# A change to a kernel

A Trainium2 kernel in raw Bass for eight cores. Each change is traced through the code before it is run; then its result is given, and at the end why.

## The inputs

From the reference program:

~~~python
kernel_name = 'mk_seq_postln_d1_jaxref_1024_4cdcf6'
def setup_inputs(seed: int = 0):
    np.random.seed(seed)
    _w = jnp.asarray
    def _L0_attn_setup():
        import jax, jax.numpy as jnp
        import numpy as np
        D_MODEL = 1024
        N_HEADS = 16
        def get_freqs(seq, n_dim):
            inv = 1.0 / 10000.0 ** (jnp.arange(0, n_dim, 2, dtype=jnp.float32) / n_dim)
            pos = jnp.arange(seq, dtype=jnp.float32)
            return pos[:, None] * inv[None, :]
        def rope(x, freq):
            xf = x.astype(jnp.float32)
            x1 = xf[..., 0::2]
            x2 = xf[..., 1::2]
            cos = jnp.cos(freq)[None, :, None, :]
            sin = jnp.sin(freq)[None, :, None, :]
            r1 = x1 * cos - x2 * sin
            r2 = x1 * sin + x2 * cos
            out = jnp.stack([r1, r2], axis=-1).reshape(x.shape)
            return out.astype(x.dtype)
        key = jax.random.key(seed)
        k1, k2, k3, k4, k5 = jax.random.split(key, 5)
        batch, seq = (2, 2048)
        x = jax.random.normal(k1, (batch, seq, D_MODEL), dtype=jnp.float16)
        scale = jnp.float16(0.02)
        qw = jax.random.normal(k2, (D_MODEL, D_MODEL), dtype=jnp.float16) * scale
        kw = jax.random.normal(k3, (D_MODEL, D_MODEL), dtype=jnp.float16) * scale
        vw = jax.random.normal(k4, (D_MODEL, D_MODEL), dtype=jnp.float16) * scale
        ow = jax.random.normal(k5, (D_MODEL, D_MODEL), dtype=jnp.float16) * scale
        return {'x': x, 'qw': qw, 'kw': kw, 'vw': vw, 'ow': ow}
    _L0_attn_in = _L0_attn_setup()
    def _L0_ffn_setup():
        import jax, jax.numpy as jnp
        import numpy as np
        H = 1024
        I = 4096
        E = 4
        LN_EPS = 1e-12
        def _layer_norm(x, gamma, beta, eps=LN_EPS):
            mu = jnp.mean(x, axis=-1, keepdims=True)
            var = jnp.mean(jnp.square(x - mu), axis=-1, keepdims=True)
            return (x - mu) * jax.lax.rsqrt(var + eps) * gamma + beta
        key = jax.random.key(seed)
        ks = jax.random.split(key, 8)
        B, S = (4, 512)
        scale = 0.02
        return {'hidden_states': jax.random.normal(ks[0], (B, S, H), jnp.float32), 'W_router': jax.random.normal(ks[1], (H, E), jnp.float32) * scale, 'W1': jax.random.normal(ks[2], (E, H, I), jnp.float32) * scale, 'b1': jax.random.normal(ks[3], (E, I), jnp.float32) * scale, 'Wo': jax.random.normal(ks[4], (I, H), jnp.float32) * scale, 'bo': jax.random.normal(ks[5], (H,), jnp.float32) * scale, 'ln_gamma': jnp.ones((H,), jnp.float32), 'ln_beta': jnp.zeros((H,), jnp.float32)}
    _L0_ffn_in = _L0_ffn_setup()
    _d = {
        "L0_attn_x": _L0_attn_in["x"],
        "L0_attn_qw": _L0_attn_in["qw"],
        "L0_attn_kw": _L0_attn_in["kw"],
        "L0_attn_vw": _L0_attn_in["vw"],
        "L0_attn_ow": _L0_attn_in["ow"],
        "L0_ffn_W_router": _L0_ffn_in["W_router"],
        "L0_ffn_W1": _L0_ffn_in["W1"],
        "L0_ffn_b1": _L0_ffn_in["b1"],
        "L0_ffn_Wo": _L0_ffn_in["Wo"],
        "L0_ffn_bo": _L0_ffn_in["bo"],
        "L0_ffn_ln_gamma": _L0_ffn_in["ln_gamma"],
        "L0_ffn_ln_beta": _L0_ffn_in["ln_beta"],
    }
    _x0 = _d["L0_attn_x"]
    _d["L0_attn_x"] = jax.random.normal(jax.random.fold_in(jax.random.key(seed), 1), (16, 2048, 1024), dtype=_x0.dtype)
    del _x0
    return _d
~~~

## The kernel

This version passes the check below. Parts that the changes do not touch are left out, as marked.

~~~python
import numpy as np
import concourse.bass as bass
import concourse.mybir as mybir
from concourse.bass_utils import run_bass_kernel_spmd
F32 = mybir.dt.float32
F16 = mybir.dt.float16
I32 = mybir.dt.int32
U8 = mybir.dt.uint8
AF = mybir.ActivationFunctionType
ALU = mybir.AluOpType
AX = mybir.AxisListType
D = 1024
S = 2048
# ... lines 14 to 16 left out
NH = 16
NCH = 8
TG = 512
NTG = S // TG
NP = NH // 2
NGR = NTG * NP
NE = 4
DFF = 4096
NIC = DFF // 128
# ... lines 26 to 29 left out
NBIG = 16
NSMALL = 3
NB = NBIG + NSMALL
NST = 2 * NBIG + NSMALL
# ... lines 34 to 40 left out
        self.nc, self.base, self.at, self.hi = nc, base, lo, hi
    def alloc(self, name, shape, dtype):
        per_part = int(np.prod(shape[1:])) * mybir.dt.size(dtype)
        h = self.nc.alloc_sbuf_tensor_at(name, list(shape), dtype, offset=self.base + self.at)
        self.at += (per_part + 31) // 32 * 32
        assert self.at <= self.hi, (name, self.at, self.hi)
        return h
def build():
# ... lines 49 to 66 left out
    gd_d = nc.dram_tensor("gd", [NST, 128, NIC, 2, 128], F16, kind="Internal").ap()
# ... lines 68 to 84 left out
    for name, v in parts:
        v = np.broadcast_to(np.asarray(v, np.float32), (128, np.asarray(v).shape[-1]))
        KO[name] = (sum(c.shape[1] for c in cols), v.shape[1])
# ... lines 88 to 94 left out
    RP = Region(nc, base, 0, FREE0)
    attc_s = RP.alloc("attc", [128, 640], F16)
    id16_s, id64_s, mskt_s, mskq_s, ones_s = (attc_s[:, 128 * i:128 * i + 128] for i in range(5))
    id32_s = RP.alloc("id32", [128, 128], F32)
    vec_s = RP.alloc("vecs", [128, 32], F32)
    eps5_s = RP.alloc("eps5", [128, 1], F32)
    eps12_s = RP.alloc("eps12", [128, 1], F32)
# ... lines 102 to 108 stand in the diff
    RA = Region(nc, base, FREE0, E0)
    qT_s = [RA.alloc(f"qT{p}", [128, S], F16) for p in range(NP)]
    kT_s = [RA.alloc(f"kT{p}", [128, S], F16) for p in range(NP)]
    vp_s = RA.alloc("vp", [128, 12 * 1040], F16)
# ... lines 113 to 121 left out
    xts_s += [RX.alloc(f"xts{i}", [128, NCH * TG], F16) for i in range(1, NTG)]
# ... lines 123 to 126 left out
    RE = Region(nc, base, E0, E1)
# ... lines 128 to 132 left out
    RE = Region(nc, base, E1, CAP)
    raw_s = [RE.alloc(f"raw{i}", [65, 1024], F32) for i in range(3)]
# ... lines 135 to 140 left out
    xrow_s = [RE.alloc(f"xrow{i}", [128, D], F16) for i in range(2)]
    z_s = [RE.alloc(f"z{i}", [128, D], F32) for i in range(2)]
# ... lines 143 to 189 left out
    RW = Region(nc, base, X0, X1)
    woh_s = RW.alloc("woh", [128, NIC * D], F16)
    wol_s = RW.alloc("wol", [128, NIC * D], F16)
    y_s = [RW.alloc(f"y{i}", [128, D], F32) for i in range(2)]
    sq16_s = RW.alloc("sq16", [128, D], F16)
    gt_s = [nc.alloc_sbuf_tensor_at(f"gt{i}", [128, NIC * 256], F16,
# ... lines 196 to 200 left out
    PA = nc.alloc_psum_tensor("PA", [128, 2048], F32)
    PB = nc.alloc_psum_tensor("PB", [128, 1024], F32)
    PC = nc.alloc_psum_tensor("PC", [128, 1024], F32)
    def sem(name):
        return nc.alloc_semaphore(name=f"sem_{name}")
# ... lines 206 to 208 left out
    d_ow, d_wv = sem("d_ow"), sem("d_wv")
    d_wqk = [sem(f"d_wqk{i}") for i in range(2)]
    d_ro = [sem(f"d_ro{i}") for i in range(2)]
    d_xrow = [sem(f"d_xrow{i}") for i in range(2)]
    d_su, d_sl, d_rs, d_bc = sem("d_su"), sem("d_sl"), sem("d_rs"), sem("d_bc")
    d_x1st = [sem(f"d_x1st{i}") for i in range(2)]
# ... lines 215 to 218 left out
    d_gst = [sem(f"d_gst{i}") for i in range(3)]
    d_gt = [[sem(f"d_gt{i}_{q}") for q in range(4)] for i in range(2)]
    d_tail, d_bo = sem("d_tail"), sem("d_bo")
    d_out = [sem(f"d_out{i}") for i in range(2)]
    k_eps = sem("k_eps")
    proj_t, rope_rd, rope_v = sem("proj_t"), sem("rope_rd"), sem("rope_v")
    vproj_t, vev_s, vf_k, vone_v = sem("vproj_t"), sem("vev_s"), sem("vf_k"), sem("vone_v")
    mx_t, mx_v, negc_v, crow_t, crow_k = (sem("mx_t"), sem("mx_v"), sem("negc_v"), sem("crow_t"),
                                          sem("crow_k"))
    sc_t, exp_s, hi_s, lo_p, pv_t = (
        sem("sc_t"), sem("exp_s"), sem("hi_s"), sem("lo_p"), sem("pv_t"))
    raw_k, rc_v, mul_p, ath_p, atl_p = (sem("raw_k"), sem("rc_v"), sem("mul_p"), sem("ath_p"),
                                        sem("atl_p"))
    ow_t, z_v, ms_s, var_v, rt_s, x1_v = (sem("ow_t"), sem("z_v"), sem("ms_s"), sem("var_v"),
                                          sem("rt_s"), sem("x1_v"))
    lg_v, oh_v, rank_t, bin_v, rh_v, id_t, id_v = (
        sem("lg_v"), sem("oh_v"), sem("rank_t"), sem("bin_v"), sem("rh_v"), sem("id_t"),
        sem("id_v"))
# ... lines 237 to 243 stand in the diff
        sem("ovar_v"), sem("ort_s"), sem("out_v"))
    from concourse.bass_core_rust import IndirectOffsetOnAxis
    def group(s, g):
        return s * NGR + g
    def n_units(g):
        return 4 * (g // NP) + 4
    def unit0(s, g):
        qg, p = g // NP, g % NP
        return s * 320 + NP * 2 * qg * (qg + 1) + p * n_units(g)
    def unit_cols(g, kt):
        return max(0, kt - 4 * (g // NP)) * 128
    def split(n):
        return n % 4 != 3
    def splits(n):
        return n + 1 - (n + 1) // 4
    def split_unit(a):
        return a // 3 * 4 + a % 3
    def v_tile(kt):
        k, v = (splits(kt) - 1, vp_s) if split(kt) else (kt // 4, vf_s)
# ... lines 263 to 284 stand in the diff
        return kc_s[:, o:o + n]
    def bin_tiles(b):
        return [2 * b, 2 * b + 1] if b < NBIG else [NBIG + b]
    def bin_cols(b):
        return (256 * b, 256) if b < NBIG else (256 * NBIG + 128 * (b - NBIG), 128)
    NG = NIC * NB
    def sync_prog(E):
# ... lines 292 to 397 left out
        for i in range(2):
            E.wait_ge(d_x1st[i], 16 * 8 * NSEQ)
        E.wait_ge(ow_t, 16 * NSEQ)
        E.wait_ge(z_v, 16 * NSEQ)
# ... lines 402 to 409 left out
        for t in range(NT):
            if t >= 4:
                E.wait_ge(lg_v, t - 3)
            E.dma_start(out=xr_s[t % 4][:],
# ... lines 414 to 431 stand in the diff
                            ).then_inc(d_gt[st % 2][q], 16)
        for k in range(NIC):
            if k < 2:
                E.wait_ge(sll_v, 2 * (NIC * 4 - 1 + k))
# ... lines 436 to 449 stand in the diff
            n = unit0(s, g) + kt
            if split(n):
                a = splits(n) - 1
                c0 = unit_cols(g, kt)
                E.wait_ge(exp_s, n + 1)
                E.wait_ge(hi_s, a + 1)
                if a >= 3:
                    E.wait_ge(pv_t, split_unit(a - 3) + 1)
                E.tensor_tensor(both(elo_s[a % 3])[:, :, c0:512], both(e32_s[a % 3])[:, :, c0:512],
                                both(ehi_s[a % 3])[:, :, c0:512], ALU.subtract).then_inc(lo_p, 1)
        def normalize(s, g, step):
            G, p = group(s, g), g % NP
            raw = raw_s[G % 3]
# ... lines 463 to 513 left out
        for ic in range(NIC):
# ... lines 515 to 520 left out
        E.dma_start(out=bo_s[:], in_=bo_d).then_inc(d_bo, 16)
# ... lines 522 to 529 left out
        for st in range(NST):
# ... lines 531 to 547 left out
    def tensor_prog(E):
        E.wait_ge(d_const, 16 * 2)
        def qk_task(s, qd, w, tg):
            u = s * 32 + qd * 8 + w * 4 + tg
            ps = PA[:, (u % 2) * 1024:(u % 2) * 1024 + 1024]
# ... lines 553 to 558 left out
            for dc in range(NCH):
                rhs = xts_s[tg][:, dc * TG:(dc + 1) * TG]
                for eo in range(2):
                    mm = E.matmul(ps[:, eo * 512:(eo + 1) * 512],
                                  wqk_s[qd % 2][w][:, dc * 256 + eo * 128:dc * 256 + eo * 128 + 128],
                                  rhs, start=(dc == 0), stop=(dc == NCH - 1))
            mm.then_inc(proj_t, 1)
        def v_task(s, half, tt):
            u = s * 32 + half * 16 + tt
            ps = PB[:, (u % 2) * 512:(u % 2) * 512 + 512]
            if tt == 0:
                E.wait_ge(d_wv, 16 * (2 * s + half + 1))
            if u >= 2:
                E.wait_ge(vev_s, u - 1)
            for dc in range(NCH):
                c = dc * TG + tt % 4 * 128
                mm = E.matmul(ps, xts_s[tt // 4][:, c:c + 128],
                              wv_s[:, dc * 512:(dc + 1) * 512],
# ... lines 577 to 599 stand in the diff
            if G:
                E.wait_ge(crow_k, 2 * G)
            for h in range(2):
                for j in range(4):
                    mm = E.matmul(PB[96:97, 512 * h + 128 * j:512 * h + 128 * j + 128],
                                  negc_s[:, 4 * h + j:4 * h + j + 1], id16_s,
                                  start=True, stop=True)
            mm.then_inc(crow_t, 1)
        def scores(s, g, kt):
            G, qg, p = group(s, g), g // NP, g % NP
            n = unit0(s, g) + kt
            c0 = unit_cols(g, kt)
            ps = PA[:, (n % 2) * 1024:(n % 2) * 1024 + 1024]
            if n >= 2:
                E.wait_ge(exp_s, n - 1)
                if split(n - 2):
                    E.wait_ge(hi_s, splits(n - 2))
            if kt == 0:
                E.wait_ge(crow_k, 2 * (G + 1))
            for h in range(2):
                r = slice(64 * h, 64 * h + 64)
                E.matmul(ps[:, h * 512 + c0:h * 512 + 512], kT_s[p][r, kt * 128:(kt + 1) * 128],
                         qT_s[p][r, qg * 512 + c0:qg * 512 + 512], start=True, stop=False,
                         tile_position=(64 * h, 0))
            for h in range(2):
                mm = E.matmul(ps[:, h * 512 + c0:h * 512 + 512], ones_s[64 * h:64 * h + 1, :],
                              crow_s[G % 3][64 * h:64 * h + 1, c0:512], start=False,
                              stop=(kt < 4 * qg), tile_position=(64 * h, 0))
            if kt >= 4 * qg:
                for h in range(2):
                    mm = E.matmul(ps[:, h * 512 + c0:h * 512 + c0 + 128], id64_s, mskt_s,
                                  start=False, stop=True)
            mm.then_inc(sc_t, 1)
        def values(s, g, kt):
# ... lines 634 to 636 left out
            if kt == 0 and G:
                E.wait_ge(raw_k, G)
            if split(n):
                a = splits(n) - 1
                E.wait_ge(hi_s, a + 1)
                parts = (ehi_s[a % 3], elo_s[a % 3])
            else:
                E.wait_ge(exp_s, n + 1)
                parts = (ef_s[n // 4 % 2],)
            for lo, src in enumerate(parts):
                if lo:
                    E.wait_ge(lo_p, splits(n))
                for h in range(2):
                    v0 = 65 * (2 * p + h)
                    mm = E.matmul(PB[0:65, h * 512 + c0:h * 512 + 512], v_tile(kt)[:, v0:v0 + 65],
# ... lines 652 to 659 stand in the diff
        def output_part(tt, ps, pairs):
            for c in pairs:
                for lo in range(2):
                    at = (atlo_s if lo else athi_s)[c][:, tt * 128:(tt + 1) * 128]
                    for jg in range(2):
                        mm = E.matmul(ps[:, jg * 512:(jg + 1) * 512], at,
# ... lines 666 to 699 stand in the diff
                E.wait_ge(raw_k, NGR * s)
            for qd in range(4):
                for w in range(2):
                    for tg in range(NTG):
# ... lines 704 to 707 left out
            E.wait_ge(vone_v, s + 1)
            for w in range(2):
                E.wait_ge(d_ro[w], 16 * 32 * (s + 1))
            for g in range(2):
# ... lines 712 to 732 stand in the diff
        E.matmul(PA[:, 0:128], tri_s[:, 0:128], ohh_s[:], start=True, stop=True)
        E.matmul(PA[:, 512:640], tri_s[:, 128:256], ohh_s[:], start=True,
                 stop=True).then_inc(rank_t, 1)
        E.wait_ge(rh_v, 1)
        for t in range(NT):
            mm = E.matmul(PB[:, 0:2 * NST], ohl_s[:, t * 128:(t + 1) * 128],
                          rh_s[:, t * 2 * NST:(t + 1) * 2 * NST],
                          start=(t == 0), stop=(t == NT - 1))
        mm.then_inc(id_t, 1)
        E.wait_ge(id_v, 1)
        def bin_transposes(b):
            for st in bin_tiles(b):
                PX = (PB, PC)[st % 2]
# ... lines 746 to 748 left out
                for c in range(NCH):
                    mm = E.transpose(PX[:, c * 128:(c + 1) * 128],
# ... lines 751 to 758 left out
        for ic in range(NIC):
# ... lines 760 to 762 left out
            for b in range(NB):
# ... lines 764 to 772 left out
                ps = PA[:, (G % 4) * 512:(G % 4) * 512 + n]
# ... lines 774 to 776 left out
                for dc in range(NCH):
# ... lines 778 to 781 left out
                    E.matmul(ps, wh, xh, start=(dc == 0), stop=False)
                    E.matmul(ps, wh, xl, start=False, stop=False)
                    mm = E.matmul(ps, wl, xh, start=False, stop=(dc == NCH - 1))
                mm.then_inc(ff_t, 1)
                low = E.get_value_cache()
                for k in range(16):
                    a = nc.lookup_mloc(w1t_s[ip][k]).addr + 254
                    E.free_register(low.lookup(off * 2 + a).val)
                E.free_register(low.lookup(off * 2).val)
# ... lines 791 to 817 stand in the diff
        def exps(s, g, kt):
            n = unit0(s, g) + kt
            c0 = unit_cols(g, kt)
            ps = both(PA[:, (n % 2) * 1024:(n % 2) * 1024 + 1024])[:, :, c0:512]
            E.wait_ge(sc_t, n + 1)
            if split(n):
                a = splits(n) - 1
                if a >= 3:
                    E.wait_ge(lo_p, a - 2)
                E.activation(both(e32_s[a % 3])[:, :, c0:512], ps, AF.Exp,
                             scale=SCALE).then_inc(exp_s, 1)
                if a >= 3:
                    E.wait_ge(pv_t, split_unit(a - 3) + 1)
                E.activation(both(ehi_s[a % 3])[:, :, c0:512], ps, AF.Exp,
                             scale=SCALE).then_inc(hi_s, 1)
            else:
                if n >= 8:
# ... lines 835 to 846 stand in the diff
            for h in range(2):
                E.activation(crow_s[G % 3][64 * h:64 * h + 1, :],
                             PB[96:97, 512 * h:512 * h + 512], AF.Copy).then_inc(crow_k, 1)
        def layer_norm(s, k, tt):
            t = s * 16 + k * 4 + tt
            E.wait_ge(z_v, t + 1)
            E.activation(sq16a_s[:], z_s[t % 2][:], AF.Square, accum_out=vec_s[:, 10:11])
            E.mul(vec_s[:, 1:2], vec_s[:, 8:9], 1.0 / D)
            E.drain()
            E.square(vec_s[:, 2:3], vec_s[:, 1:2]).then_inc(ms_s, 1)
            E.wait_ge(var_v, t + 1)
            E.activation(vec_s[:, 4:5], vec_s[:, 3:4], AF.Sqrt, bias=eps5_s[:]).then_inc(rt_s, 1)
        for s in range(NSEQ):
            if s > 0:
                E.wait_ge(pv_t, 320 * s)
            for half in range(2):
                for tt in range(16):
                    u = s * 32 + half * 16 + tt
                    E.wait_ge(vproj_t, u + 1)
                    home = v_tile(tt)[:, half * 520:half * 520 + 520].rearrange(
                        "p (h c) -> p h c", c=65)[:, :, 0:64]
                    ps = PB[:, (u % 2) * 512:(u % 2) * 512 + 512]
                    if split(tt):
                        E.activation(home, ps.rearrange("p (h c) -> p h c", c=64),
                                     AF.Copy).then_inc(vev_s, 1)
                    else:
                        st = vst_s[u // 4 % 2]
                        E.activation(st[:], ps, AF.Copy).then_inc(vev_s, 1)
                        E.wait_ge(vev_s, u + 1)
                        E.activation(home, st[:, :].rearrange("p (h c) -> p h c", c=64),
                                     AF.Copy).then_inc(vf_k, 1)
            E.wait_ge(rope_v, 32 * (s + 1))
            for w in range(2):
# ... lines 880 to 901 stand in the diff
            for dc in range(NCH):
                k = ic * 4 + dc // 2
                E.wait_ge(d_slab[k % 2], 16 * (k // 2 + 1))
                E.activation(w1t_s[ic % 2][2 * dc][:],
                             stage_s[k % 2][:, dc % 2 * 512:dc % 2 * 512 + 512],
                             AF.Copy).then_inc(slh_s, 1)
        def high_rows(b):
            for st in bin_tiles(b):
                PX = (PB, PC)[st % 2]
                E.wait_ge(tr_t, st + 1)
                E.activation(xh_all[:, :, st * 128:(st + 1) * 128],
                             PX[:, :].rearrange("p (d c) -> p d c", c=128),
                             AF.Copy).then_inc(trh_s, 1)
# ... lines 915 to 918 left out
        for ic in range(NIC):
# ... lines 920 to 945 left out
        for st in range(NST):
# ... lines 947 to 963 left out
    def route(E):
# ... lines 965 to 986 left out
        E.tensor_tensor(te(ge_s), te(ge_s), per_e(kc("first")), ALU.mult)
# ... lines 988 to 1119 left out
        E.tensor_copy(a, PB[:, NST:2 * NST])
        E.drain()
        E.scalar_tensor_tensor(v, PB[:, 0:NST], 128.0, a, ALU.mult, ALU.add)
        E.drain()
        E.scalar_tensor_tensor(w, v, 0.0, kc("past"), ALU.is_equal, ALU.mult)
        E.tensor_scalar(a, v, 1.0, 0.0, ALU.subtract, ALU.max)
        E.drain()
        E.scalar_tensor_tensor(v, v, -1.0, w, ALU.add, ALU.add)
        E.tensor_copy(idg_s[:], a)
        E.drain()
        E.tensor_copy(ids_s[:], v)
        E.drain().then_inc(id_v, 1)
    def vector_prog(E):
# ... lines 1133 to 1138 stand in the diff
            cols = slice(tg * TG, (tg + 1) * TG)
            if qd == 0 and w == 0:
                E.wait_ge(d_cs[tg], 32 * (s + 1))
            E.wait_ge(proj_t, u + 1)
            E.tensor_tensor(both(rt1_s), ps, ccs_s[:, cols].unsqueeze(1).broadcast_to([128, 2, TG]),
                            ALU.mult)
            E.tensor_tensor(both(rt2_s), ps, sss_s[:, cols].unsqueeze(1).broadcast_to([128, 2, TG]),
                            ALU.mult).then_inc(rope_rd, 1)
# ... lines 1147 to 1150 left out
            E.tensor_tensor(ro_s[w][:, cols], rt1_s[:, 0:TG], rt2_s[:, TG:2 * TG], ALU.subtract)
            E.tensor_tensor(ro_s[w][:, S + tg * TG:S + (tg + 1) * TG], rt1_s[:, TG:2 * TG],
                            rt2_s[:, 0:TG], ALU.add).then_inc(rope_v, 1)
            E.drain()
# ... lines 1155 to 1200 stand in the diff
                    for tg in range(NTG):
                        rotate(s, qd, w, tg)
            E.wait_ge(vev_s, 32 * (s + 1))
            E.wait_ge(vf_k, 8 * (s + 1))
# ... lines 1205 to 1207 left out
            E.drain().then_inc(vone_v, 1)
            for w in range(2):
                E.wait_ge(d_ro[w], 16 * 32 * (s + 1))
            for g in range(2):
# ... lines 1212 to 1231 stand in the diff
                E.wait_ge(ff_t, (ic - 1) * NB)
            for dc in range(NCH):
                E.wait_ge(slh_s, ic * NCH + dc + 1)
                E.tensor_tensor(w1t_s[ic % 2][2 * dc + 1][:],
                                stage_s[(ic * 4 + dc // 2) % 2][:, dc % 2 * 512:dc % 2 * 512 + 512],
                                w1t_s[ic % 2][2 * dc][:], ALU.subtract).then_inc(sll_v, 1)
        def low_rows(b):
            for st in bin_tiles(b):
                PX = (PB, PC)[st % 2]
                E.wait_ge(trh_s, st + 1)
                E.tensor_tensor(xl_all[:, :, st * 128:(st + 1) * 128],
                                PX[:, :].rearrange("p (d c) -> p d c", c=128),
                                xh_all[:, :, st * 128:(st + 1) * 128],
                                ALU.subtract).then_inc(trl_v, 1)
        w1_low(0)
        low_rows(0)
        for ic in range(NIC):
# ... lines 1249 to 1268 left out
        bank = (PA[:, 0:1024], PA[:, 1024:2048], PB[:, :], PC[:, :])
        for st in range(NST):
# ... lines 1271 to 1273 left out
            E.scalar_tensor_tensor(y[:], bank[st % 4], 1.0, y[:], ALU.mult, ALU.add,
                                   accum_out=vec_s[:, 12:13]).then_inc(tz_v, 1)
# ... lines 1276 to 1284 left out
            E.scalar_tensor_tensor(y[:], y[:], vec_s[:, 5:6], r[:], ALU.mult, ALU.add,
                                   accum_out=vec_s[:, 14:15]).then_inc(ty_v, 1)
# ... lines 1287 to 1367 left out
~~~

## The check

Each version is built for the chip and then run in the instruction-level simulator with its race detector on. The run must end, and the outputs must be finite and agree with the reference within bounds. A version can fail by a data race, a semaphore race, a deadlock, NaN or inf, wrong values, a read of memory that it has not written, or a refusal by the build. The simulator fills memory that was never written with NaN and refuses most reads of bytes that still belong to an earlier tile. The race detector takes semaphore waits and drains, with what follows from them, as order. Queue order serves between TensorE's matmuls and transposes, except in the row-tile case below; on another engine it does not order a compute instruction's write after an earlier compute instruction's read, whatever the distance. It also counts as data races, when nothing orders them, two engines on one PSUM bank and 32-partition quadrant, reads included; two matmuls from different row tiles of one tiling mode into one bank and quadrant; and two Pool instructions in which different Q7 cores both read or both write the same 16 partitions, the cores being counted from each operand's start partition. A wait on an engine's compute instruction covers its earlier compute instructions. Most reads of SBUF or PSUM bytes last written under another tensor's name are refused, padding included.

## Change 1, to the kernel above

~~~diff
--- before.py
+++ after.py
@@ -102,7 +102,7 @@
     idg_s = RP.alloc("idg", [128, NST], I32)
     ids_s = RP.alloc("ids", [128, NST], I32)
     bexp_s = RP.alloc("bexp", [128, NB], I32)
-    mxc_s = [RP.alloc(f"mxc{i}", [128, 32], F32) for i in range(2)]
+    mxc_s = [RP.alloc(f"mxc{i}", [128, 64], F32) for i in range(2)]
     negc_s = RP.alloc("negc", [128, 8], F16)
     sm_in = [RP.alloc(f"smin{i}", [128, 8], F32) for i in range(2)]
     sm_rc = [RP.alloc(f"smrc{i}", [128, 8], F32) for i in range(2)]
@@ -237,7 +237,7 @@
     tr_t, trh_s, trl_v = sem("tr_t"), sem("trh_s"), sem("trl_v")
     slh_s, sll_v, ff_t, gel_s, gh_s, gl_v = (sem("slh_s"), sem("sll_v"), sem("ff_t"),
                                              sem("gel_s"), sem("gh_s"), sem("gl_v"))
-    woh_k, wol_k, y_t = sem("woh_k"), sem("wol_k"), sem("y_t")
+    woh_k, wol_k, joint_t, y_t = sem("woh_k"), sem("wol_k"), sem("joint_t"), sem("y_t")
     xb_p, rb_p = sem("xb_p"), sem("rb_p")
     tz_v, tms_s, tvar_v, trt_s, ty_v, oms_s, ovar_v, ort_s, out_v = (
         sem("tz_v"), sem("tms_s"), sem("tvar_v"), sem("trt_s"), sem("ty_v"), sem("oms_s"),
@@ -263,22 +263,38 @@
         return v[:, k * 1040:(k + 1) * 1040]
     def both(t):
         return t[:, :].rearrange("p (h c) -> p h c", h=2)
+    def chunk(g, i):
+        return i - 4 if g % NP == 2 and g > NP and 4 <= i < 8 else None
     TASKS = [(g, k) for g in range(NGR) for k in range(n_units(g))]
-    def done_tasks(g, i):
-        qg, m = g // NP, g % NP * n_units(g) + i
-        return min(320, unit0(0, g) + i + 4 * qg + 8 + m // (8 * (qg + 1)))
-    def tasks(g, i):
-        return TASKS[done_tasks(g, i):done_tasks(g, i + 1)]
+    WHEN, LAST_AT, HALF = {}, {}, {}
+    taken = n_units(0) + n_units(1)
+    for g in range(NGR):
+        for i in range(n_units(g)):
+            m = unit0(0, g) + i + 1
+            goal = min(320, m + 4 * (g // NP) + (12 if g >= NP - 2 else 8)
+                       + (g % NP * n_units(g) + i + 1) // (8 * (g // NP + 1)))
+            WHEN[g, i] = TASKS[taken:min(goal, taken + 2)] if chunk(g, i) is None else []
+            taken += len(WHEN[g, i])
+            for a, k in WHEN[g, i]:
+                if k == n_units(a) - 1:
+                    LAST_AT[a] = m - 1
+                    assert m + 3 <= unit0(0, a)
+    assert taken == 320
+    def widths(g, k):
+        qg = g // NP
+        w = 512 if k % (qg + 1) < qg else 128 * (k // (qg + 1) + 1)
+        return [256, w - 256] if w > 256 else [w]
+    for g, k in TASKS:
+        HALF[g, k] = sum(len(widths(a, b)) for a, b in TASKS[:unit0(0, g) + k])
+    NHALF = HALF[TASKS[-1]] + 2
+    def half0(s, g, k):
+        return s * NHALF + HALF[g, k]
     def ready(g, i, after):
-        m = unit0(0, g) + i - after
-        if m < 0:
-            return []
-        gg, k = TASKS[m]
-        return [a for a, b in tasks(gg, k) if b == n_units(a) - 1]
-    def bursts(g):
-        if g == NGR - 1:
-            return NTG - 1
-        return g // NP - 1 if g % NP == 2 and g > NP else None
+        return [a for a, m in LAST_AT.items() if m == unit0(0, g) + i - after]
+    def next_unit(g, i):
+        return (g, i + 1) if i + 1 < n_units(g) else (g + 1, 0)
+    def units():
+        return [(g, i) for g in range(NGR) for i in range(n_units(g))]
     LAG = 3
     def kc(name):
         o, n = KO[name]
@@ -414,18 +430,27 @@
                         in_=x1f_d[t * 128:(t + 1) * 128, :]).then_inc(d_xr[t % 4], 16)
         for k in range(2, NIC * 4):
             w1_load(k)
+        def g_joint(q):
+            last = (8 * q + 7) * NB + 1
+            for i in range(3):
+                E.wait_ge(d_gst[i], 16 * ((last - i) // 3 + 1))
+            if q < 2:
+                E.wait_ge(ff_t, NG if q else (NIC - 1) * NB)
+            else:
+                E.wait_ge(joint_t, q - 1)
+            for st in range(4):
+                E.dma_start(out=gt_s[q % 2][:, st * 2048:(st + 1) * 2048],
+                            in_=gd_d[st, :, 8 * q:8 * q + 8].rearrange("p a h c -> p (a h c)")
+                            ).then_inc(d_gt[q % 2][st], 16)
         def g_load(st):
             b = st // 2 if st < 2 * NBIG else st - NBIG
             last = (NIC - 1) * NB + b
             for i in range(3):
-                n = (last - i) // 3 + 1
-                E.wait_ge(d_gst[i], 16 * n)
-            if st == 0:
-                E.wait_ge(ff_t, (NIC - 1) * NB)
-            elif st == 1:
-                E.wait_ge(ff_t, NG)
+                E.wait_ge(d_gst[i], 16 * ((last - i) // 3 + 1))
+            if st == 4:
+                E.wait_ge(joint_t, 3)
             else:
-                E.wait_ge(y_t, st - 1)
+                E.wait_ge(y_t, max(4, st - 1))
             for q in range(4):
                 E.dma_start(out=gt_s[st % 2][:, q * 2048:(q + 1) * 2048],
                             in_=gd_d[st, :, 8 * q:8 * q + 8].rearrange("p a h c -> p (a h c)")
@@ -436,14 +461,12 @@
             else:
                 E.wait_ge(wol_k, k - 1)
             E.dma_start(out=stage_s[k % 2][:], in_=wo_d[k]).then_inc(d_slab[k % 2], 16)
-            if k == 1:
-                g_load(0)
-            elif k == 16:
-                g_load(1)
+            if k in (1, 7, 15, 27):
+                g_joint((1, 7, 15, 27).index(k))
         E.wait_ge(wol_k, NIC)
         for dst, srcp in ((gam_s, gam_d), (bet_s, bet_d)):
             E.dma_start(out=dst[:], in_=srcp).then_inc(d_tail, 16)
-        for st in range(2, NST):
+        for st in range(4, NST):
             g_load(st)
     def pool_prog(E):
         def lows(s, g, kt):
@@ -577,23 +600,25 @@
                               start=(dc == 0), stop=(dc == NCH - 1))
             mm.then_inc(vproj_t, 1)
         def max_task(s, g, k):
-            G, qg, p = group(s, g), g // NP, g % NP
+            qg, p = g // NP, g % NP
             j, ch = k // (qg + 1), k % (qg + 1)
-            n = unit0(s, g) + k
             q0 = qg * 512 + j * 128
-            w = 512 if ch < qg else 128 * (j + 1)
-            if n:
-                E.wait_ge(mx_v, n)
-            for h in range(2):
-                r = slice(64 * h, 64 * h + 64)
-                mm = E.matmul(PC[:, h * 512:h * 512 + w], qT_s[p][r, q0:q0 + 128],
-                              kT_s[p][r, ch * 512:ch * 512 + w], start=True, stop=(ch < qg),
-                              tile_position=(64 * h, 0))
-            if ch == qg:
+            for half, w in enumerate(widths(g, k)):
+                n = half0(s, g, k) + half
+                b0, k0 = n % 2 * 256, ch * 512 + half * 256
+                if n >= 2:
+                    E.wait_ge(mx_v, n - 1)
+                masked = ch == qg and j // 2 == half
                 for h in range(2):
-                    mm = E.matmul(PC[:, h * 512 + 128 * j:h * 512 + 128 * j + 128], id64_s,
-                                  mskq_s, start=False, stop=True)
-            mm.then_inc(mx_t, 1)
+                    r = slice(64 * h, 64 * h + 64)
+                    mm = E.matmul(PC[:, b0 + h * 512:b0 + h * 512 + w], qT_s[p][r, q0:q0 + 128],
+                                  kT_s[p][r, k0:k0 + w], start=True, stop=not masked,
+                                  tile_position=(64 * h, 0))
+                if masked:
+                    for h in range(2):
+                        c = b0 + h * 512 + j % 2 * 128
+                        mm = E.matmul(PC[:, c:c + 128], id64_s, mskq_s, start=False, stop=True)
+                mm.then_inc(mx_t, 1)
         def shift_rows(s, g):
             G = group(s, g)
             E.wait_ge(negc_v, G + 1)
@@ -652,8 +677,8 @@
                                   src[:, h * 512 + c0:h * 512 + 512], start=(kt == 0 and lo == 0),
                                   stop=(kt == n_units(g) - 1))
             mm.then_inc(pv_t, 1)
-        def values_back(s, g, i, first):
-            while i < LAG and g > first:
+        def values_back(s, g, i):
+            while i < LAG and g > 0:
                 g, i = g - 1, i + n_units(g - 1)
             if i >= LAG:
                 values(s, g, i - LAG)
@@ -666,34 +691,30 @@
                                       ow_s[:, c * D + jg * 512:c * D + (jg + 1) * 512],
                                       start=(c == 0 and lo == 0), stop=(c == NP - 1 and lo == 1))
             return mm
-        def output_rows(s, g, k, first):
-            last = unit0(s, g) + n_units(g)
-            t = s * 16 + 4 * k
-            early = NP if k < NTG - 1 else NP - 3
-            E.wait_ge(atl_p, group(s, NP * k) + early)
-            E.wait_ge(d_ow, 16 * (s + 1))
-            E.wait_ge(mx_v, s * 320 + done_tasks(g, n_units(g)))
-            mm = output_part(0, PC, range(early))
-            if k < NTG - 1:
-                mm.then_inc(ow_t, 1)
-            for i in range(n_units(g), n_units(g) + LAG):
-                values_back(s, g, i, first)
-            E.wait_ge(exp_s, last)
-            E.wait_ge(hi_s, splits(last - 1))
-            if k < NTG - 1:
-                output_part(1, PA[:, 0:1024], range(NP)).then_inc(ow_t, 1)
-                output_part(2, PA[:, 1024:2048], range(NP)).then_inc(ow_t, 1)
-                E.wait_ge(z_v, t + 1)
-                output_part(3, PC, range(NP)).then_inc(ow_t, 1)
-                E.wait_ge(z_v, t + 3)
+        def output_chunk(s, k, tt):
+            t = s * 16 + 4 * k + tt
+            if tt == 0:
+                E.wait_ge(atl_p, group(s, NP * k) + NP)
+                E.wait_ge(d_ow, 16 * (s + 1))
             else:
-                output_part(1, PA[:, 0:1024], range(early))
-                output_part(2, PA[:, 1024:2048], range(early))
-                E.wait_ge(raw_k, group(s, g) + 1)
-                output_part(3, PB, range(early))
-                E.wait_ge(atl_p, group(s, g) + 1)
-                for tt, ps in enumerate((PC[:, :], PA[:, 0:1024], PA[:, 1024:2048], PB[:, :])):
-                    output_part(tt, ps, range(early, NP)).then_inc(ow_t, 1)
+                E.wait_ge(z_v, t)
+            output_part(tt, PC, range(NP)).then_inc(ow_t, 1)
+        def output_rows(s):
+            early = NP - 3
+            E.wait_ge(atl_p, group(s, NGR - NP) + early)
+            E.wait_ge(mx_v, (s + 1) * NHALF)
+            output_part(0, PC, range(early))
+            for i in range(n_units(NGR - 1), n_units(NGR - 1) + LAG):
+                values_back(s, NGR - 1, i)
+            E.wait_ge(exp_s, 320 * (s + 1))
+            E.wait_ge(hi_s, splits(320 * (s + 1) - 1))
+            output_part(1, PA[:, 0:1024], range(early))
+            output_part(2, PA[:, 1024:2048], range(early))
+            E.wait_ge(raw_k, NGR * (s + 1))
+            output_part(3, PB, range(early))
+            E.wait_ge(atl_p, NGR * (s + 1))
+            for tt, ps in enumerate((PC[:, :], PA[:, 0:1024], PA[:, 1024:2048], PB[:, :])):
+                output_part(tt, ps, range(early, NP)).then_inc(ow_t, 1)
         for s in range(NSEQ):
             if s > 0:
                 E.wait_ge(z_v, 16 * s)
@@ -712,21 +733,19 @@
                 for k in range(n_units(g)):
                     max_task(s, g, k)
                 shift_rows(s, g)
-            first = 0
-            for g in range(NGR):
-                nu = n_units(g)
-                for i in range(nu):
-                    scores(s, g, i)
-                    for a in ready(g, i, 2):
-                        shift_rows(s, a)
-                    values_back(s, g, i, first)
-                    if g == first and i == 0 and g:
-                        E.wait_ge(z_v, s * 16 + 4 * bursts(g - 1) + 4)
-                    for a, k in tasks(g, i):
-                        max_task(s, a, k)
-                if bursts(g) is not None:
-                    output_rows(s, g, bursts(g), first)
-                    first = g + 1
+            for g, i in units():
+                scores(s, g, i)
+                for a in ready(g, i, 2):
+                    shift_rows(s, a)
+                values_back(s, g, i)
+                if chunk(g, i) is not None:
+                    E.wait_ge(mx_v, max(half0(s, a, k) + len(widths(a, k)) for a, k in WHEN[g, 3]))
+                    output_chunk(s, g // NP - 1, chunk(g, i))
+                if i >= 4 and chunk(g, i - 1) == 3 or i == 0 and g and chunk(g - 1, n_units(g - 1) - 1) == 3:
+                    E.wait_ge(z_v, s * 16 + 4 * ((g if i else g - 1) // NP))
+                for a, k in WHEN[g, i]:
+                    max_task(s, a, k)
+            output_rows(s)
         E.wait_ge(oh_v, 1)
         E.wait_ge(z_v, 16 * NSEQ)
         E.wait_ge(d_rc, 64)
@@ -791,27 +810,36 @@
                 E.free_register(r)
         E.wait_ge(gel_s, NG)
         bank = (PA[:, 0:1024], PA[:, 1024:2048], PB[:, :], PC[:, :])
-        for st in range(NST):
-            ps, g = bank[st % 4], gt_s[st % 2]
-            if st >= 4:
-                E.wait_ge(tz_v, st - 3)
+        def second(ps, g, ic):
+            gh, gl = g[:, 0:128], g[:, 128:256]
+            for j in (0, 512):
+                E.matmul(ps[:, j:j + 512], gh, woh_s[:, ic * D + j:ic * D + j + 512],
+                         start=(ic == 0), stop=False)
+            for j in (0, 512):
+                E.matmul(ps[:, j:j + 512], gh, wol_s[:, ic * D + j:ic * D + j + 512],
+                         start=False, stop=False)
+            for j in (0, 512):
+                mm = E.matmul(ps[:, j:j + 512], gl, woh_s[:, ic * D + j:ic * D + j + 512],
+                              start=False, stop=(ic == NIC - 1))
+            return mm
+        for ic in range(NIC):
+            E.wait_ge(woh_k, ic + 1)
+            E.wait_ge(wol_k, ic + 1)
+            for st in range(4):
+                if ic % 8 == 0:
+                    E.wait_ge(d_gt[ic // 8 % 2][st], 16 * (ic // 16 + 1))
+                at = st * 2048 + ic % 8 * 256
+                mm = second(bank[st], gt_s[ic // 8 % 2][:, at:at + 256], ic)
+                if ic == NIC - 1:
+                    mm.then_inc(y_t, 1)
+            if ic % 8 == 7 and ic < NIC - 1:
+                mm.then_inc(joint_t, 1)
+        for st in range(4, NST):
+            E.wait_ge(tz_v, st - 3)
             for ic in range(NIC):
                 if ic % 8 == 0:
                     E.wait_ge(d_gt[st % 2][ic // 8], 16 * (st // 2 + 1))
-                if st == 0:
-                    E.wait_ge(woh_k, ic + 1)
-                    E.wait_ge(wol_k, ic + 1)
-                gh = g[:, ic * 256:ic * 256 + 128]
-                gl = g[:, ic * 256 + 128:ic * 256 + 256]
-                for j in (0, 512):
-                    E.matmul(ps[:, j:j + 512], gh, woh_s[:, ic * D + j:ic * D + j + 512],
-                             start=(ic == 0), stop=False)
-                for j in (0, 512):
-                    E.matmul(ps[:, j:j + 512], gh, wol_s[:, ic * D + j:ic * D + j + 512],
-                             start=False, stop=False)
-                for j in (0, 512):
-                    mm = E.matmul(ps[:, j:j + 512], gl, woh_s[:, ic * D + j:ic * D + j + 512],
-                                  start=False, stop=(ic == NIC - 1))
+                mm = second(bank[st % 4], gt_s[st % 2][:, ic * 256:ic * 256 + 256], ic)
             mm.then_inc(y_t, 1)
     def scalar_prog(E):
         E.wait_ge(k_eps, 1)
@@ -835,12 +863,6 @@
                     E.wait_ge(pv_t, n - 7)
                 E.activation(both(ef_s[n // 4 % 2])[:, :, c0:512], ps, AF.Exp,
                              scale=SCALE).then_inc(exp_s, 1)
-        def result_out(s, g):
-            G = group(s, g)
-            E.wait_ge(pv_t, unit0(s, g) + n_units(g))
-            if G >= 3:
-                E.wait_ge(mul_p, G - 2)
-            E.activation(raw_s[G % 3][:], PB[0:65, :], AF.Copy).then_inc(raw_k, 1)
         def shift_out(s, g):
             G = group(s, g)
             E.wait_ge(crow_t, G + 1)
@@ -880,22 +902,15 @@
                 E.wait_ge(d_ro[w], 16 * 32 * (s + 1))
             shift_out(s, 0)
             shift_out(s, 1)
-            first = 0
-            for g in range(NGR):
-                nu = n_units(g)
-                for i in range(nu):
-                    exps(s, g, i)
-                    if g == first and g and i == 0:
-                        layer_norm(s, bursts(g - 1), 3)
-                    for a in ready(g, i, 3):
-                        shift_out(s, a)
-                    if i == LAG - 1 and g > first:
-                        result_out(s, g - 1)
-                if bursts(g) is not None:
-                    result_out(s, g)
-                    first = g + 1
-                    for tt in range(3 if g < NGR - 1 else 4):
-                        layer_norm(s, bursts(g), tt)
+            for g, i in units():
+                exps(s, g, i)
+                for a in ready(g, i, 3):
+                    shift_out(s, a)
+                for a, b in ((g, i - 1), (g - 1, n_units(g - 1) - 1))[i == 0:(i == 0) + 1]:
+                    if a >= 0 and chunk(a, b) is not None:
+                        layer_norm(s, a // NP - 1, chunk(a, b))
+            for tt in range(4):
+                layer_norm(s, NTG - 1, tt)
         def w1_high(ic):
             if ic >= 2:
                 E.wait_ge(ff_t, (ic - 1) * NB)
@@ -1133,6 +1148,9 @@
         E.memset(eps5_s[:], LN_EPS_OUT)
         E.memset(eps12_s[:], LN_EPS_IN).then_inc(k_eps, 1)
         E.wait_ge(d_const, 16 * 2)
+        for i in range(2):
+            E.memset(mxc_s[i][:], -3.0e38)
+        E.drain()
         def rotate(s, qd, w, tg):
             u = s * 32 + qd * 8 + w * 4 + tg
             ps = both(PA[:, (u % 2) * 1024:(u % 2) * 1024 + 1024])
@@ -1155,46 +1173,57 @@
         def max_part(s, g, k):
             qg = g // NP
             j, ch = k // (qg + 1), k % (qg + 1)
-            w = 512 if ch < qg else 128 * (j + 1)
-            n = unit0(s, g) + k
-            E.wait_ge(mx_t, n + 1)
-            E.tensor_reduce(mxc_s[g % 2][:].rearrange("p (h j c) -> p h j c", h=2, j=4)[:, :, j, ch],
-                            both(PC)[:, :, 0:w], AX.X, ALU.max).then_inc(mx_v, 1)
+            for half, w in enumerate(widths(g, k)):
+                n = half0(s, g, k) + half
+                c = half + (2 + 2 * ch if ch < qg else 0)
+                E.wait_ge(mx_t, n + 1)
+                E.tensor_reduce(
+                    mxc_s[g % 2][:].rearrange("p (h j c) -> p h j c", h=2, j=4)[:, :, j, c],
+                    both(PC)[:, :, n % 2 * 256:n % 2 * 256 + w],
+                    AX.X, ALU.max).then_inc(mx_v, 1)
         def max_all(s, g):
             G = group(s, g)
             E.drain()
             if G:
                 E.wait_ge(crow_t, G)
             E.tensor_reduce(negc_s[:].rearrange("p (h j) -> p h j", h=2),
-                            mxc_s[g % 2][:].rearrange("p (h j c) -> p h j c", h=2, j=4)[:, :, :, 0:g // NP + 1],
+                            mxc_s[g % 2][:].rearrange("p (h j c) -> p h j c", h=2, j=4)
+                            [:, :, :, 0:2 * (g // NP) + 2],
                             AX.X, ALU.max, negate=True).then_inc(negc_v, 1)
             E.drain()
+        def result_out(s, g):
+            G = group(s, g)
+            E.wait_ge(pv_t, unit0(s, g) + n_units(g))
+            if G >= 3:
+                E.wait_ge(mul_p, G - 2)
+            E.tensor_copy(raw_s[G % 3][:], PB[0:65, :]).then_inc(raw_k, 1)
         def reciprocals(s, g):
             G = group(s, g)
             E.wait_ge(d_sl, 16 * (G + 1))
             if G >= 2:
                 E.wait_ge(d_rs, 16 * (G - 1))
             E.reciprocal(sm_rc[G % 2][:], sm_in[G % 2][:]).then_inc(rc_v, 1)
-        def residual_norm(s, k):
-            for tt in range(4):
-                t = s * 16 + k * 4 + tt
-                z = z_s[t % 2]
-                ps = (PC[:, :], PA[:, 0:1024], PA[:, 1024:2048], PC[:, :] if k < NTG - 1 else PB[:, :])[tt]
-                E.wait_ge(ow_t, t + 1)
-                E.wait_ge(d_xrow[t % 2], 16 * (t // 2 + 1))
-                if t >= 2:
-                    E.wait_ge(d_x1st[t % 2], 16 * (t // 2))
-                E.scalar_tensor_tensor(z[:], ps, 1.0, xrow_s[t % 2][:], ALU.mult, ALU.add,
-                                       accum_out=vec_s[:, 8:9]).then_inc(z_v, 1)
-                E.wait_ge(ms_s, t + 1)
-                E.scalar_tensor_tensor(vec_s[:, 3:4], vec_s[:, 10:11], 1.0 / D, vec_s[:, 2:3],
-                                       ALU.mult, ALU.subtract).then_inc(var_v, 1)
-                E.drain()
-                E.wait_ge(rt_s, t + 1)
-                E.reciprocal(vec_s[:, 5:6], vec_s[:, 4:5])
-                E.drain()
-                E.tensor_scalar(z[:], z[:], vec_s[:, 1:2], vec_s[:, 5:6], ALU.subtract,
-                                ALU.mult).then_inc(x1_v, 1)
+        def residual(s, k, tt, ps):
+            t = s * 16 + k * 4 + tt
+            z = z_s[t % 2]
+            E.wait_ge(ow_t, t + 1)
+            E.wait_ge(d_xrow[t % 2], 16 * (t // 2 + 1))
+            if t >= 2:
+                E.wait_ge(d_x1st[t % 2], 16 * (t // 2))
+            E.scalar_tensor_tensor(z[:], ps, 1.0, xrow_s[t % 2][:], ALU.mult, ALU.add,
+                                   accum_out=vec_s[:, 8:9]).then_inc(z_v, 1)
+        def norm(s, k, tt):
+            t = s * 16 + k * 4 + tt
+            z = z_s[t % 2]
+            E.wait_ge(ms_s, t + 1)
+            E.scalar_tensor_tensor(vec_s[:, 3:4], vec_s[:, 10:11], 1.0 / D, vec_s[:, 2:3],
+                                   ALU.mult, ALU.subtract).then_inc(var_v, 1)
+            E.drain()
+            E.wait_ge(rt_s, t + 1)
+            E.reciprocal(vec_s[:, 5:6], vec_s[:, 4:5])
+            E.drain()
+            E.tensor_scalar(z[:], z[:], vec_s[:, 1:2], vec_s[:, 5:6], ALU.subtract,
+                            ALU.mult).then_inc(x1_v, 1)
         for s in range(NSEQ):
             for qd in range(4):
                 for w in range(2):
@@ -1212,20 +1241,26 @@
                 for k in range(n_units(g)):
                     max_part(s, g, k)
                 max_all(s, g)
-            for g in range(NGR):
-                nu = n_units(g)
-                for i in range(nu):
-                    for a, k in tasks(g, i):
-                        max_part(s, a, k)
-                        if k == n_units(a) - 1:
-                            max_all(s, a)
-                    if i == 0 and g >= 2:
-                        reciprocals(s, g - 2)
-                if g == NGR - 1:
-                    reciprocals(s, g - 1)
-                    reciprocals(s, g)
-                if bursts(g) is not None:
-                    residual_norm(s, bursts(g))
+            for g, i in units():
+                if i == LAG - 1 and g:
+                    result_out(s, g - 1)
+                for a, k in WHEN[g, i]:
+                    max_part(s, a, k)
+                    if k == n_units(a) - 1:
+                        max_all(s, a)
+                for a, b in ((g, i - 1), (g - 1, n_units(g - 1) - 1))[i == 0:(i == 0) + 1]:
+                    if a >= 0 and chunk(a, b) is not None:
+                        norm(s, a // NP - 1, chunk(a, b))
+                if chunk(g, i) is not None:
+                    residual(s, g // NP - 1, chunk(g, i), PC[:, :])
+                if i == 0 and g >= 2:
+                    reciprocals(s, g - 2)
+            result_out(s, NGR - 1)
+            reciprocals(s, NGR - 2)
+            reciprocals(s, NGR - 1)
+            for tt, ps in enumerate((PC[:, :], PA[:, 0:1024], PA[:, 1024:2048], PB[:, :])):
+                residual(s, NTG - 1, tt, ps)
+                norm(s, NTG - 1, tt)
         route(E)
         def w1_low(ic):
             if ic >= 2:
~~~

### Trace

Step 1. The hunks in order.
- `mxc_s` grows to 64 columns; `joint_t` is a new semaphore.
- `done_tasks`, `tasks` and `bursts` give way to `chunk`, `WHEN`, `LAST_AT`, `widths`, `HALF`, `NHALF`, `half0`, `units` (host tables only).
- sync: `g_joint` loads quarters for four slot tiles into `gt_s`; `g_load` starts at st 4.
- tensor: `max_task` is split into 256-column halves of PC; `output_rows` becomes `output_chunk` plus a final `output_rows`; the main loop is flattened; the second FFN layer interleaves four tiles (`second`).
- scalar: `result_out` leaves; the layer norms are placed by `chunk`.
- vector: memset of `mxc_s`, `max_part` over halves, `result_out` arrives, `residual` and `norm` are split.

Step 2. Space. `mxc_s` adds 2 x 128 = 256 bytes per partition in a region whose limit is on left-out lines. Growth is small, so no sum is formed.

Step 3. Do the host asserts hold? 320 tasks: 8 x (4+8+12+16) = 320, and `taken` starts at 8. For group 8 (8 units), the last task must be taken by m <= unit0(8)-3. Group 7 aims at m + 12 + (28+2)//8 = m+15 there, above the needed 8+3 = 11. For group 16 the goal in group 15 is m + 4 + 12 + (56+6)//16 = m+19, against 15 needed. The pause in group 10 begins with a lead of 17 at m = unit0(11)-4, so `taken` is unit0(11)+13, past the 8 units of group 11. Later groups regain one task per unit under the cap `taken + 2`. Nothing here looks like a refusal by the build.

Step 4. Indices of the maxima. For qg 3, ch 2 half 1: c = 1+2+4 = 7. The view "(h j c)" over 64 columns has c = 8, so 7 fits. The diagonal chunk uses c 0 and 1; when w <= 256 it writes only c 0, and c 1 keeps the memset -3.0e38 or an older value. Can an older value be stale? For fixed j the diagonal width depends on j only, so c 1 of j 0 and 1 is never written. Reads take 2*qg+2 columns, all written. At a new sequence, qg returns to 0 and columns 0..1 alone are read. The values are sound, and the memset is followed by `E.drain()`.

Step 5. `max_task` on PSUM. PC is `[128, 1024]` F32, 4 KiB per partition, two 2 KiB banks of 512 columns. `b0 = n % 2 * 256`, so the writes for h = 0 land in `PC[:, b0:b0+w]` and those for h = 1 in `PC[:, b0+512:b0+512+w]`. Both values of b0 lie inside the same bank: columns 0:256 and 256:512 of bank 0, and likewise of bank 1. The ping-pong is therefore between halves of a bank, not between banks.

First trips, group 0: k=0 has w=128, n=0; k=1 has w=256, n=1; k=2 has w=384, split [256, 128], n=2 and 3.
- n=0: matmuls write PC 0:128 and 512:640, then the masked matmuls, then mx_t = 1.
- n=1: `if n >= 2` is false, so no wait; matmuls write PC 256:512 and 768:1024.
- VectorE n=0: `E.wait_ge(mx_t, n + 1)` passes at mx_t = 1 and the reduce reads PC 0:128 and 512:640.

What orders the n=1 matmuls against the n=0 reduce? The reduce waits only for the n=0 matmul; the n=1 matmul waits for nothing. Both span all 128 partitions, hence all four quadrants, of banks 0 and 1.

Step 6. A middle trip, n=2. `E.wait_ge(mx_v, n - 1)` asks mx_v >= 1, so reduce 0 is finished; reduce 1, which reads columns 256:512, may be running while n=2 writes 0:256 of the same banks. In general `mx_v >= n-1` covers reads 0..n-2, never n-1. The last half, `NHALF - 1`, behaves alike. The removed wait was `E.wait_ge(mx_v, n)`, which covered the immediately preceding read. Could another wait stand between? Between two halves of one task only this wait is printed, and in the prologue the loop `for k in range(n_units(g)): max_task(s, g, k)` adds none. The Trainium skill's PSUM page says a different address in the same bank and quadrant still collides, and that a TensorE write beside a VectorE read raises an error and spoils the data. The check names this as a data race. The finding stands: every adjacent pair of halves is exposed.

Step 7. `start=True` in the second half clears the bits of the whole bank. Does it break the mask accumulation of the other half? The masked matmul of n is issued before the matmuls of n+1, and the Trainium skill's TensorE page has matmuls complete in program order. Nothing accumulates afterwards into half n, so values are unharmed by the flags.

Step 8. `result_out` on VectorE reads `PB[0:65, :]`, quadrants 0 to 2. The shift rows use `PB[96:97]`, quadrant 3, read by ScalarE. Different quadrants; `values` waits `raw_k` at kt 0. This holds.

Step 9. Output chunks. `WHEN[g, 3]` gives the last task before the pause; `half0 + len(widths)` counts all halves up to it, so every reduce is done before `output_chunk` writes PC. Chunks after the first wait `z_v` for t, and max tasks resume after `z_v` of 4*qg, the end of chunk 3. `norm` precedes the next `residual` on VectorE, and ScalarE's next `layer_norm` waits `z_v`, whose increment covers the earlier `norm`. No conflict shows.

Step 10. `g_joint` counts: q=0 and q=2 bring `d_gt[0][st]` to 16 and 32, matching `16 * (ic // 16 + 1)`; st 4 then brings 48 = 16*(4//2+1). q=2 waits `joint_t >= 1` (ic 7 done), which needs woh_k 8, already loaded by k=15. q=3 at k=27 waits for ic 15. st 5 overwrites `gt_s[1]` after y_t 4. No cycle.

Step 11. Weighing. The schedule tables, FFN loads and norms close. The one fault found is in step 5: PE writes and VectorE reads on one bank and quadrant, unordered from the first two halves on, and in every sequence. It depends on no timing for a detector that judges by order, and it is met in the first prologue, ahead of anything else. The forecast is a data race.

Verdict before the run: it fails with a data race (chance of passing: 4 in 100).

### Result

The version failed with a data race.

~~~text
PsumBankConflict: PSUM bank conflict (core 0): DVE READ(PC) and the earlier PE WRITE(PC) both use PSUM bank 6, partitions 0-31, and nothing orders them: the earlier instruction is PE instruction #773 and engine DVE is only synchronized with PE instructions through #772.
Prior Instruction I-6977 :  PE Matmult out=[dt.float32@PC_set+256:[[1024, 128], [1, 256]]] in=[dt.float16@kT0_66_set:[[2048, 64], [1, 256]], dt.float16@qT0_58_set+128:[[2048, 64], [1, 128]]] start_tensor_calc=True stop_tensor_calc=False tile_size=(64, 128) tile_position=(0, 0) 
Current Instruction I-73659 : DVE TensorReduce out=[dt.float32@mxc0_51_set:[[64, 128], [32, 2]]] in=[dt.float32@PC_set:[[1024, 128], [512, 2], [1, 128]]] op=AluOpType.max axis=AxisListType.X  update:S[sem_mx_v]++1
~~~

## Trying a fix

Step 5 found this. PE instruction #773 is the n=1 matmul at `PC_set+256`, which waits for nothing. `DVE TensorReduce` I-73659 is the n=0 read, ordered only through #772. Both use bank 6. Each buffer needs its own bank, and the heads' row tiles need separate banks too, so the split must go by head.

~~~diff
--- before.py
+++ after.py
@@ -284,5 +284,5 @@
         qg = g // NP
         w = 512 if k % (qg + 1) < qg else 128 * (k // (qg + 1) + 1)
-        return [256, w - 256] if w > 256 else [w]
+        return [w, w]
     for g, k in TASKS:
         HALF[g, k] = sum(len(widths(a, b)) for a, b in TASKS[:unit0(0, g) + k])
@@ -604,19 +604,15 @@
             j, ch = k // (qg + 1), k % (qg + 1)
             q0 = qg * 512 + j * 128
-            for half, w in enumerate(widths(g, k)):
-                n = half0(s, g, k) + half
-                b0, k0 = n % 2 * 256, ch * 512 + half * 256
+            for h, w in enumerate(widths(g, k)):
+                n = half0(s, g, k) + h
                 if n >= 2:
                     E.wait_ge(mx_v, n - 1)
-                masked = ch == qg and j // 2 == half
-                for h in range(2):
-                    r = slice(64 * h, 64 * h + 64)
-                    mm = E.matmul(PC[:, b0 + h * 512:b0 + h * 512 + w], qT_s[p][r, q0:q0 + 128],
-                                  kT_s[p][r, k0:k0 + w], start=True, stop=not masked,
-                                  tile_position=(64 * h, 0))
-                if masked:
-                    for h in range(2):
-                        c = b0 + h * 512 + j % 2 * 128
-                        mm = E.matmul(PC[:, c:c + 128], id64_s, mskq_s, start=False, stop=True)
+                r = slice(64 * h, 64 * h + 64)
+                mm = E.matmul(PC[:, h * 512:h * 512 + w], qT_s[p][r, q0:q0 + 128],
+                              kT_s[p][r, ch * 512:ch * 512 + w], start=True, stop=(ch < qg),
+                              tile_position=(64 * h, 0))
+                if ch == qg:
+                    c = h * 512 + j * 128
+                    mm = E.matmul(PC[:, c:c + 128], id64_s, mskq_s, start=False, stop=True)
                 mm.then_inc(mx_t, 1)
         def shift_rows(s, g):
@@ -1174,12 +1170,10 @@
             qg = g // NP
             j, ch = k // (qg + 1), k % (qg + 1)
-            for half, w in enumerate(widths(g, k)):
-                n = half0(s, g, k) + half
-                c = half + (2 + 2 * ch if ch < qg else 0)
+            for h, w in enumerate(widths(g, k)):
+                n = half0(s, g, k) + h
+                c = 32 * h + 8 * j + ch
                 E.wait_ge(mx_t, n + 1)
-                E.tensor_reduce(
-                    mxc_s[g % 2][:].rearrange("p (h j c) -> p h j c", h=2, j=4)[:, :, j, c],
-                    both(PC)[:, :, n % 2 * 256:n % 2 * 256 + w],
-                    AX.X, ALU.max).then_inc(mx_v, 1)
+                E.tensor_reduce(mxc_s[g % 2][:, c:c + 1], PC[:, h * 512:h * 512 + w],
+                                AX.X, ALU.max).then_inc(mx_v, 1)
         def max_all(s, g):
             G = group(s, g)
@@ -1189,5 +1183,5 @@
             E.tensor_reduce(negc_s[:].rearrange("p (h j) -> p h j", h=2),
                             mxc_s[g % 2][:].rearrange("p (h j c) -> p h j c", h=2, j=4)
-                            [:, :, :, 0:2 * (g // NP) + 2],
+                            [:, :, :, 0:g // NP + 1],
                             AX.X, ALU.max, negate=True).then_inc(negc_v, 1)
             E.drain()
~~~

Each task has two halves, one per head: head 0 in bank 6, head 1 in bank 7. The wait for `n - 1` covers the last read of the same bank, while the read left open uses the other. `NHALF` becomes 640, and every `mx_v` target follows from `widths`. `max_all` reads only columns written for its group. The risk is a second fault in the FFN loads, where `g_joint` waits at k=7 beside left-out lines. Chance of passing: 77 in 100.

The patched version passed the check.

The patched version passed, though it was not run on a chip: head 0 keeps bank 6 and head 1 bank 7, and the wait covers the last read of the same bank. The patch cures the fault and keeps the two-deep overlap. It gives up column halves, so reduces per sequence rise from 576 to 640. "so the split must go by head" is too strong: waiting for `mx_v` at `n` before each half also orders them.

## Why change 1 failed

The deciding rule, in the check above, goes by bank and 32-partition quadrant, not by address. Before the change, `if n: E.wait_ge(mx_v, n)` protected the lines. A chip can be harmed where the accesses overlap in time: the Trainium skill's PSUM page measures a TensorE write against a VectorE read in one bank and quadrant as PSUM_COLLISION, with mostly wrong data for the reader. This kernel was not run on a chip.

The trace in hindsight. The forecast was right, by the true cause. Steps 5 and 6 decided it, and the message names the pair that step 5 works out.

Two things are false. The first is in step 6, "every adjacent pair of halves is exposed": between groups 0 and 1 of the prologue, `shift_rows` waits `negc_v`, which follows all reduces of group 0, and the wait on `mx_v` that stands before `output_chunk` covers all halves taken before the pause. Pairs within one task, and pairs within the loop of a prologue group, are exposed. The second is in step 3: at m = unit0(8)-3 the unit is the first of group 7, so the sum is 28+1 and not 28+2, and at m = unit0(16)-3 it is 56+5 and not 56+6. Both quotients stay 3, so the leads of 15 and 19 hold.

The other recounted numbers hold: 320 tasks, lead 17 giving unit0(11)+13, column 7, and 48 on `d_gt`. Since the failing version was built and ran, the host asserts of steps 2 and 3 held. The pass of the patched version agrees with steps 8, 9 and 10, whose lines the patch leaves alone, apart from the `mx_v` counts that follow from `widths`. The column layout of step 4 and the flags between column halves in step 7 are gone from the patched version, so its pass does not test them.

To carry over. When a PSUM buffer is split so that one engine writes one part while another reads the other, compute the 2 KiB bank of each part; if they share bank and quadrant, whatever orders a write must take in the immediately preceding read too, not only the one before it.
